# A change to a kernel

A Trainium2 kernel in Tile for eight cores. Each change is traced through the code before it is run; then its result is given, and at the end why.

## The inputs

From the reference program:

~~~python
kernel_name = 'mk_xattn_ffn_d1_seqx_r4_4c352e'
~~~

The reference program's inputs, by name, type and shape, before any split over the cores:

~~~text
x: bfloat16 [4, 512, 512]
ctx_1024: bfloat16 [4, 512, 256]
L0_xattn_Wq: bfloat16 [128, 256]
L0_xattn_bq: bfloat16 [128]
L0_xattn_Wk: bfloat16 [128, 256]
L0_xattn_bk: bfloat16 [128]
L0_ffn_W_up: bfloat16 [512, 512]
L0_ffn_W_down: bfloat16 [512, 512]
L0_ffn_W_gate: bfloat16 [8, 512]
L0_ffn_W_expert: bfloat16 [512, 512]
~~~

## The kernel

This version passes the check below.

~~~python
import concourse.bass as bass
import concourse.tile as tile
from concourse import mybir
from concourse.libnrt import (
    PhysicalAddress,
    get_dma_mask_from_physical,
    logical_to_physical_core_id,
)
BF = mybir.dt.bfloat16
F32 = mybir.dt.float32
ACTF = mybir.ActivationFunctionType
ALU = mybir.AluOpType
AX = mybir.AxisListType
ENG = mybir.EngineType
EPS = 1e-5
def input_shard_spec():
    return {
        "x": (("core_a", "core_b"), "hbm", None),
        "ctx_1024": (("core_a", "core_b"), None, None),
    }
def kernel(tc, ins, outs):
    nc = tc.nc
    ins = {k: v[tuple(slice(None) for _ in v.shape)] for k, v in ins.items()}
    x, ctx = ins["x"], ins["ctx_1024"]
    wq, wk = ins["L0_xattn_Wq"], ins["L0_xattn_Wk"]
    bq, bk = ins["L0_xattn_bq"], ins["L0_xattn_bk"]
    w_up, w_down = ins["L0_ffn_W_up"], ins["L0_ffn_W_down"]
    w_gate, w_exp = ins["L0_ffn_W_gate"], ins["L0_ffn_W_expert"]
    out = outs[0][:, :, :]
    with (
        tc.sbuf_pool(name="work", bufs=1) as wp,
        tc.psum_pool(name="ps_tp", bufs=1) as ptp,
        tc.psum_pool(name="ps_mm", bufs=3) as pmm,
    ):
        PIECES = [(0, 0, 256), (0, 256, 256), (1, 0, 256), (1, 256, 256)]
        recv = [wp.tile([128, 8, n], BF, name=f"recv{i}") for i, (_, _, n) in enumerate(PIECES)]
        osb = wp.tile([128, 2, 512], BF, name="osb")
        ctx_s = wp.tile([128, 4, 256], BF, name="ctx_s")
        ctx_v = ctx[0].rearrange("(t p) c -> p t c", p=128)
        wqk_s = wp.tile([128, 2, 256], BF, name="wqk_s")
        bqk_r = wp.tile([1, 2, 128], BF, name="bqk_r")
        x_s = wp.tile([128, 2, 512], BF, name="x_s")
        wup_s = wp.tile([128, 4, 512], BF, name="wup_s")
        wdn_s = wp.tile([128, 4, 512], BF, name="wdn_s")
        wex_s = wp.tile([128, 4, 512], BF, name="wex_s")
        wg_s = wp.tile([8, 512], BF, name="wg_s")
        ident = wp.tile([128, 128], BF, name="ident")
        warm = wp.tile([128, 512], BF, name="warm")
        nones = wp.tile([128, 128], BF, name="nones")
        one = wp.tile([1, 1], BF, name="one")
        epst = wp.tile([128, 1], F32, name="epst")
        with tc.collective(
            replica_groups=[list(range(8))], shared_outs=[r[:] for r in recv], sems=2 * len(PIECES)
        ) as cc:
          with tc.manual_schedule(engines={ENG.PE, ENG.DVE, ENG.Activation, ENG.Pool}):
            nc.sync.dma_start(out=ctx_s[:, 0:2, :], in_=ctx_v[:, 0:2, :])
            nc.sync.dma_start(out=ctx_s[:, 2:4, :], in_=ctx_v[:, 2:4, :])
            nc.sync.dma_start(out=wqk_s[:, 0, :], in_=wq)
            nc.sync.dma_start(out=wqk_s[:, 1, :], in_=wk)
            nc.sync.dma_start(out=x_s[:], in_=x[0].rearrange("(t p) d -> p t d", p=128))
            nc.sync.dma_start(out=bqk_r[:, 0, :], in_=bq.rearrange("(o p) -> o p", o=1))
            nc.sync.dma_start(out=bqk_r[:, 1, :], in_=bk.rearrange("(o p) -> o p", o=1))
            nc.sync.dma_start(out=wg_s[:], in_=w_gate)
            nc.sync.dma_start(out=wup_s[:], in_=w_up.rearrange("(t p) d -> p t d", p=128))
            nc.sync.dma_start(out=wdn_s[:], in_=w_down.rearrange("(t p) d -> p t d", p=128))
            nc.sync.dma_start(out=wex_s[:], in_=w_exp.rearrange("(t p) d -> p t d", p=128))
            nc.scalar.preload_act_table_set("natural_log_exp_and_others")
            nc.vector.memset(warm[:], 0.0)
            nc.vector.memset(nones[:], -1.0 / 512.0)
            nc.vector.memset(one[:], 1.0)
            nc.vector.memset(epst[:], EPS)
            nc.gpsimd.memset(ident[:], 0.0)
            nc.gpsimd.affine_select(
                out=ident[:], in_=ident[:], compare_op=ALU.not_equal,
                fill=1.0, base=0, pattern=[[-1, 128]], channel_multiplier=1,
            )
            idn = ident[:]
            def fill(n):
                wps = pmm.tile([128, 512], F32, name="wps", tag="mm")
                for i in range(n):
                    nc.tensor.matmul(wps[:], lhsT=warm[:, 0:128], rhs=warm[:], start=True, stop=True)
            fill(4)
            ctxT = wp.tile([128, 2, 512], BF, name="ctxT")
            ctxT_p = [ptp.tile([128, 512], BF, name="ctxT_p", tag="ab"[i]) for i in range(2)]
            wkT_p = ptp.tile([128, 2, 128], BF, name="wkT_p", tag="c")
            wqT_p = ptp.tile([128, 2, 128], BF, name="wqT_p", tag="sm")
            wqkT = wp.tile([128, 2, 2, 128], BF, name="wqkT")
            for t in range(4):
                for cb in range(2):
                    nc.tensor.transpose(ctxT_p[cb][:, t * 128:(t + 1) * 128],
                                        ctx_s[:, t, cb * 128:(cb + 1) * 128], idn)
            for w, p in ((1, wkT_p), (0, wqT_p)):
                for cb in range(2):
                    nc.tensor.transpose(p[:, cb, :], wqk_s[:, w, cb * 128:(cb + 1) * 128], idn)
            nc.vector.tensor_copy(ctxT[:, 0, :], ctxT_p[0][:])
            nc.scalar.copy(ctxT[:, 1, :], ctxT_p[1][:])
            nc.vector.tensor_copy(wqkT[:, 1], wkT_p[:])
            nc.scalar.copy(wqkT[:, 0], wqT_p[:])
            fill(1)
            b_p = ptp.tile([128, 2], F32, name="b_p", tag="d")
            bqk = wp.tile([128, 2], F32, name="bqk")
            st6 = wp.tile([128, 2, 6], F32, name="st6")
            mv = wp.tile([128, 2, 2], F32, name="mv")
            ln1 = wp.tile([128, 2], F32, name="ln1")
            r1 = wp.tile([128, 2], F32, name="r1")
            xn = wp.tile([128, 2, 512], BF, name="xn")
            QT = wp.tile([128, 512], BF, name="QT")
            KT = wp.tile([128, 512], BF, name="KT")
            def proj(w, h, pool, tag):
                p = pool.tile([128, 256], F32, name="qk_p", tag=tag)
                for cb in range(2):
                    nc.tensor.matmul(p[:], lhsT=wqkT[:, w, cb, :], rhs=ctxT[:, cb, h * 256:(h + 1) * 256],
                                     start=cb == 0, stop=cb == 1)
                return p
            k0 = proj(1, 0, pmm, "mm")
            for w in range(2):
                nc.tensor.matmul(b_p[:, w:w + 1], lhsT=bqk_r[:, w, :], rhs=one[:],
                                 start=w == 0, stop=w == 1, skip_group_check=True)
            q0 = proj(0, 0, pmm, "mm")
            k1 = proj(1, 1, pmm, "mm")
            q1 = proj(0, 1, ptp, "c")
            nc.vector.bn_stats(st6[:, 0, :], x_s[:, 0, :])
            nc.vector.tensor_copy(bqk[:], b_p[:])
            nc.scalar.activation(KT[:, 0:256], k0[:], ACTF.Identity, bias=bqk[:, 1:2])
            nc.scalar.activation(KT[:, 256:512], k1[:], ACTF.Identity, bias=bqk[:, 1:2])
            nc.vector.bn_stats(st6[:, 1, :], x_s[:, 1, :])
            nc.vector.tensor_scalar(QT[:, 0:256], q0[:], bqk[:, 0:1], None, op0=ALU.add)
            nc.scalar.activation(QT[:, 256:512], q1[:], ACTF.Identity, bias=bqk[:, 0:1])
            for t in range(2):
                nc.vector.bn_aggr(mv[:, t, :], st6[:, t, :])
            PT = wp.tile([128, 4, 4, 128], BF, name="PT")
            e_ps, pes = {}, {}
            ssum = wp.tile([128, 4], F32, name="ssum")
            rs = wp.tile([128, 4], F32, name="rs")
            def qk(q):
                e_ps[q] = pmm.tile([128, 512], F32, name="e_p", tag="mm")
                nc.tensor.matmul(e_ps[q][:], lhsT=QT[:, q * 128:(q + 1) * 128], rhs=KT[:], start=True, stop=True)
            def rowmax_exp(q):
                nmax = wp.tile([128, 1], F32, name="nmax", bufs=4)
                nc.vector.reduce_max(nmax[:], e_ps[q][:], axis=AX.X, negate=True)
                pes[q] = wp.tile([128, 512], BF, name="pe", bufs=4)
                nc.scalar.activation(pes[q][:], e_ps[q][:], ACTF.Exp, bias=nmax[:], accum_out=ssum[:, q:q + 1])
            def p_tr(q, p):
                for nb in range(4):
                    nc.tensor.transpose(p[:, nb, :], pes[q][:, nb * 128:(nb + 1) * 128], idn)
            xnT = wp.tile([128, 2, 4, 128], BF, name="xnT")
            xsT = wp.tile([128, 4, 256], BF, name="xsT")
            def xT(src, name):
                p = ptp.tile([128, 4, 256], BF, name=name, tag="a")
                for kb in range(4):
                    for t in range(2):
                        nc.tensor.transpose(p[:, kb, t * 128:(t + 1) * 128], src[:, t, kb * 128:(kb + 1) * 128], idn)
                return p
            wupT = wp.tile([128, 4, 512], BF, name="wupT")
            wdnT = wp.tile([128, 4, 512], BF, name="wdnT")
            def wT(ws, h, tag):
                p = (pmm if tag == "mm" else ptp).tile([128, 2, 512], BF, name="wT_p", tag=tag)
                for j in range(2):
                    for ot in range(4):
                        nc.tensor.transpose(p[:, j, ot * 128:(ot + 1) * 128],
                                            ws[:, ot, (h * 2 + j) * 128:(h * 2 + j + 1) * 128], idn)
                return p
            x1T = wp.tile([128, 4, 256], BF, name="x1T")
            x1c = wp.tile([128, 4, 256], BF, name="x1c")
            mub = wp.tile([128, 256], BF, name="mub")
            xps = {}
            xbs = {}
            def attn(q, t):
                if t == 0:
                    xps[q] = pmm.tile([128, 128], F32, name="x1_ps", tag="mm")
                    o = xps[q][:]
                else:
                    if q == 0:
                        xbs[0] = ptp.tile([128, 2, 128], F32, name="xb0", tag="c")
                    elif q == 2:
                        xbs[1] = pmm.tile([128, 2, 128], F32, name="xb1", tag="mm")
                    o = xbs[q // 2][:, q % 2, :]
                for nb in range(4):
                    nc.tensor.matmul(o, lhsT=PT[:, q, nb, :], rhs=xnT[:, t, nb, :], start=nb == 0, stop=nb == 3)
            def resid(q, t):
                src = xps[q][:] if t == 0 else xbs[q // 2][:, q % 2, :]
                lt = slice(t * 128, (t + 1) * 128)
                nc.vector.scalar_tensor_tensor(x1T[:, q, lt], src, rs[:, q:q + 1], xsT[:, q, lt],
                                               op0=ALU.mult, op1=ALU.add)
            xsT_p = xT(x_s, "xsT_p")
            nc.vector.tensor_copy(xsT[:], xsT_p[:])
            qk(0)
            qk(1)
            nc.scalar.activation(ln1[:], mv[:, :, 1], ACTF.Ln, bias=epst[:])
            nc.scalar.activation(r1[:], ln1[:], ACTF.Exp, scale=-0.5)
            nc.gpsimd.tensor_scalar(xn[:, 1, :], x_s[:, 1, :], mv[:, 1, 0:1], r1[:, 1:2],
                                    op0=ALU.subtract, op1=ALU.mult)
            qk(2)
            wgT_p = ptp.tile([128, 4, 8], BF, name="wgT_p", tag="sm")
            for kb in range(4):
                nc.tensor.transpose(wgT_p[:, kb, :], wg_s[:, kb * 128:(kb + 1) * 128], ident[0:8, 0:8])
            wgT = wp.tile([128, 4, 8], BF, name="wgT")
            nc.scalar.copy(wgT[:], wgT_p[:])
            wup0 = wT(wup_s, 0, "b")
            wup1 = wT(wup_s, 1, "d")
            rowmax_exp(0)
            rowmax_exp(1)
            qk(3)
            pt0 = ptp.tile([128, 4, 128], BF, name="pt0", tag="c")
            p_tr(0, pt0)
            rowmax_exp(2)
            rowmax_exp(3)
            pt1 = ptp.tile([128, 4, 128], BF, name="pt1", tag="sm")
            p_tr(1, pt1)
            xnT_p = ptp.tile([128, 2, 4, 128], BF, name="xnT_p", tag="a")
            def xn_tr(t):
                for nb in range(4):
                    nc.tensor.transpose(xnT_p[:, t, nb, :], xn[:, t, nb * 128:(nb + 1) * 128], idn)
            nc.vector.tensor_scalar(xn[:, 0, :], x_s[:, 0, :], mv[:, 0, 0:1], r1[:, 0:1],
                                    op0=ALU.subtract, op1=ALU.mult)
            nc.vector.tensor_copy(PT[:, 0, :, :], pt0[:])
            xn_tr(1)
            xn_tr(0)
            nc.vector.tensor_copy(PT[:, 1, :, :], pt1[:])
            nc.vector.reciprocal(rs[:, 0:2], ssum[:, 0:2])
            pt2 = ptp.tile([128, 4, 128], BF, name="pt2", tag="c")
            p_tr(2, pt2)
            nc.scalar.copy(PT[:, 2, :, :], pt2[:])
            nc.vector.tensor_copy(xnT[:, 0], xnT_p[:, 0])
            nc.vector.reciprocal(rs[:, 2:4], ssum[:, 2:4])
            nc.vector.tensor_copy(xnT[:, 1], xnT_p[:, 1])
            pt3 = ptp.tile([128, 4, 128], BF, name="pt3", tag="sm")
            p_tr(3, pt3)
            nc.scalar.copy(PT[:, 3, :, :], pt3[:])
            for q in range(4):
                attn(q, 0)
                resid(q, 0)
            nc.scalar.copy(wupT[:, 0:2, :], wup0[:])
            nc.scalar.copy(wupT[:, 2:4, :], wup1[:])
            x1_p = ptp.tile([128, 2, 512], BF, name="x1_p", tag="a")
            mu_ps = {}
            def negmean(t, q):
                if q == 0:
                    mu_ps[t] = ptp.tile([128, 128], F32, name="mu_p", tag="sm")
                nc.tensor.matmul(mu_ps[t][:], lhsT=nones[:], rhs=x1T[:, q, t * 128:(t + 1) * 128],
                                 start=q == 0, stop=q == 3)
            def x1_tr(t):
                for q in range(4):
                    nc.tensor.transpose(x1_p[:, t, q * 128:(q + 1) * 128], x1T[:, q, t * 128:(t + 1) * 128], idn)
            attn(0, 1)
            for q in range(4):
                negmean(0, q)
            nc.vector.tensor_tensor(x1c[:, :, 0:128], x1T[:, :, 0:128],
                                    mu_ps[0][:].unsqueeze(1).to_broadcast([128, 4, 128]), op=ALU.add)
            x1_tr(0)
            attn(1, 1)
            attn(2, 1)
            attn(3, 1)
            wdn0 = wT(wdn_s, 0, "b")
            g = wp.tile([128, 2, 4, 128], BF, name="g")
            x1s = wp.tile([128, 2, 512], BF, name="x1s")
            t1 = wp.tile([128, 2, 512], F32, name="t1")
            m2 = wp.tile([128, 2, 2], F32, name="m2")
            s6 = wp.tile([128, 6], F32, name="s6")
            l2 = wp.tile([128, 2], F32, name="l2")
            r2 = wp.tile([128, 2], F32, name="r2")
            top = wp.tile([128, 2, 8], F32, name="top")
            df = wp.tile([128, 2, 2], F32, name="df")
            pr = wp.tile([128, 2, 2], F32, name="pr")
            prs = wp.tile([128, 2], F32, name="prs")
            pri = wp.tile([128, 2], F32, name="pri")
            rw = wp.tile([128, 2, 2], F32, name="rw")
            sc = wp.tile([128, 2], F32, name="sc")
            def ln2_scale(t, eps, scale):
                nc.scalar.activation(l2[:, t:t + 1], m2[:, t, 1:2], ACTF.Ln, bias=eps, scale=scale)
                nc.scalar.activation(r2[:, t:t + 1], l2[:, t:t + 1], ACTF.Exp, scale=-0.5)
            def gate_logits(t):
                lg_p = ptp.tile([128, 8], F32, name="lg_p", tag="dc"[t])
                for kb in range(4):
                    nc.tensor.matmul(lg_p[:], lhsT=x1c[:, kb, t * 128:(t + 1) * 128], rhs=wgT[:, kb, :],
                                     start=kb == 0, stop=kb == 3)
                nc.vector.max(top[:, t, :], lg_p[:])
                nc.vector.tensor_scalar(df[:, t, :], top[:, t, 0:2], top[:, t, 0:1], None, op0=ALU.subtract)
            def gate_exp(t):
                nc.scalar.activation(pr[:, t, :], df[:, t, :], ACTF.Exp, scale=r2[:, t:t + 1],
                                     accum_out=prs[:, t:t + 1])
            def gate_weights(t):
                nc.vector.reciprocal(pri[:, t:t + 1], prs[:, t:t + 1])
                nc.vector.tensor_tensor(pri[:, t:t + 1], pri[:, t:t + 1], r2[:, t:t + 1], op=ALU.mult)
                nc.vector.tensor_scalar(rw[:, t, :], pr[:, t, :], pri[:, t:t + 1], 0.0, op0=ALU.mult, op1=ALU.add,
                                        accum_out=sc[:, t:t + 1])
            def up(t):
                lt = slice(t * 128, (t + 1) * 128)
                z_p = pmm.tile([128, 4, 128], F32, name="z_p", tag="mm")
                for kb in range(4):
                    for ob in range(4):
                        nc.tensor.matmul(z_p[:, ob, :], lhsT=wupT[:, kb, ob * 128:(ob + 1) * 128],
                                         rhs=x1c[:, kb, lt], start=kb == 0 and ob == 0, stop=kb == 3,
                                         skip_group_check=True)
                nc.scalar.activation(g[:, t, :, :], z_p[:], ACTF.Relu)
            ex_ps, dn_ps = {}, {}
            def expert(i):
                t, c0, n = PIECES[i]
                ex_ps[i] = pmm.tile([128, n], F32, name="ex_p", tag="mm")
                for kb in range(4):
                    nc.tensor.matmul(ex_ps[i][:], lhsT=x1c[:, kb, t * 128:(t + 1) * 128], rhs=wex_s[:, kb, c0:c0 + n],
                                     start=kb == 0, stop=kb == 3)
            def down(i):
                t, c0, n = PIECES[i]
                dn_ps[i] = ptp.tile([128, n], F32, name="dn_p", tag=("b", "d")[i % 2])
                for kb in range(4):
                    nc.tensor.matmul(dn_ps[i][:], lhsT=g[:, t, kb, :], rhs=wdnT[:, kb, c0:c0 + n],
                                     start=kb == 0, stop=kb == 3)
            def add_expert(i):
                t, c0, n = PIECES[i]
                nc.vector.scalar_tensor_tensor(t1[:, t, c0:c0 + n], ex_ps[i][:], sc[:, t:t + 1], x1s[:, t, c0:c0 + n],
                                               op0=ALU.mult, op1=ALU.add)
            def add_shared(i):
                t, c0, n = PIECES[i]
                nc.vector.scalar_tensor_tensor(osb[:, t, c0:c0 + n], dn_ps[i][:], r2[:, t:t + 1], t1[:, t, c0:c0 + n],
                                               op0=ALU.mult, op1=ALU.add)
            nc.vector.bn_stats(s6[:], x1_p[:, 0, :])
            nc.vector.bn_aggr(m2[:, 0, :], s6[:])
            for q in range(4):
                resid(q, 1)
            gate_logits(0)
            ln2_scale(0, epst[:], 1.0)
            nc.scalar.copy(wdnT[:, 0:2, :], wdn0[:])
            up(0)
            gate_exp(0)
            gate_weights(0)
            nc.scalar.copy(x1s[:, 0, :], x1_p[:, 0, :])
            for q in range(4):
                negmean(1, q)
            nc.scalar.copy(mub[:, 128:256], mu_ps[1][:])
            x1_tr(1)
            wdn1 = wT(wdn_s, 1, "mm")
            nc.vector.tensor_copy(wdnT[:, 2:4, :], wdn1[:])
            nc.vector.tensor_tensor(x1c[:, :, 128:256], x1T[:, :, 128:256],
                                    mub[:, 128:256].unsqueeze(1).to_broadcast([128, 4, 128]), op=ALU.add)
            expert(0)
            sx = wp.tile([128, 1], F32, name="sx")
            sq = wp.tile([128, 512], BF, name="sq")
            nc.scalar.activation(x1s[:, 1, :], x1_p[:, 1, :], ACTF.Identity, accum_out=sx[:])
            nc.scalar.activation(sq[:], x1_p[:, 1, :], ACTF.Square, scale=-512.0, bias=sx[:], accum_out=m2[:, 1, 1:2])
            ln2_scale(1, epst[:], 1.0 / 512.0 ** 3)
            down(0)
            add_expert(0)
            gate_logits(1)
            add_shared(0)
            gate_exp(1)
            expert(1)
            up(1)
            add_expert(1)
            gate_weights(1)
            down(1)
            add_shared(1)
            expert(2)
            add_expert(2)
            down(2)
            add_shared(2)
            expert(3)
            add_expert(3)
            down(3)
            add_shared(3)
          out_v = out.rearrange("b s d -> (b s) d").rearrange("(r t p) d -> p r t d", r=8, t=2)
          def mask_of(rank, arm):
              chip0 = arm.logical - arm.logical % 8
              src = logical_to_physical_core_id(chip0 + rank, arm.node_id_4)
              dst = logical_to_physical_core_id(chip0, arm.node_id_4)
              return get_dma_mask_from_physical(src, dst), PhysicalAddress.from_phys(dst, node_id=arm.node_id_4)
          def lanes(rank, arm):
              return bin(mask_of(rank, arm)[0]).count("1")
          for arm in tc.SwitchCoreId([ENG.Pool, ENG.SP, ENG.Activation], n=256):
              rank = arm.logical % 8
              if rank == 0:
                  cc.wait_entry_barrier(synchronizes=[r[:] for r in recv])
                  groups = [[r for r in range(1, 8) if (lanes(r, arm) == 16) == near] for near in (True, False)]
                  for i, (t, c0, n) in enumerate(PIECES):
                      if c0 + n == 512:
                          nc.sync.dma_start(out=out_v[:, 0, t, :], in_=osb[:, t, :])
                      for k, group in enumerate(groups):
                          if not group:
                              continue
                          queue = (nc.sync, nc.scalar)[k]
                          cc.wait_inc(cc.sems[2 * i + k], sum(lanes(r, arm) for r in group),
                                      acquire=[recv[i][:, r, :] for r in group])
                          runs = []
                          for r in group:
                              if runs and runs[-1][1] == r:
                                  runs[-1][1] = r + 1
                              else:
                                  runs.append([r, r + 1])
                          for a, b in runs:
                              queue.dma_start(out=out_v[:, a:b, t, c0:c0 + n], in_=recv[i][:, a:b, :])
              else:
                  mask, pa = mask_of(rank, arm)
                  k = 0 if lanes(rank, arm) == 16 else 1
                  for i, (t, c0, n) in enumerate(PIECES):
                      cc.remote_dma(recv[i][:, rank, :], osb[:, t, c0:c0 + n], remote_sem=cc.sems[2 * i + k],
                                    pid=pa.pnc, routing_id=pa.rid, dma_engine_mask=mask)
~~~

## The check

Each version is built for the chip and then run in the instruction-level simulator with its race detector on. The run must end, and the outputs must be finite and agree with the reference within bounds. A version can fail by a data race, a semaphore race, a deadlock, NaN or inf, wrong values, a read of memory that it has not written, or a refusal by the build. The simulator fills memory that was never written with NaN and refuses most reads of bytes that still belong to an earlier tile. Tile gives a tile its slot at its first write; tiles of one tag take their slots in the order in which the code first writes them, while other ready work may be reordered; a deadlock over slots is found when the kernel is built. The race detector takes semaphore waits and drains, with what follows from them, as order. Queue order serves between TensorE's matmuls and transposes, except in the row-tile case below; on another engine it does not order a compute instruction's write after an earlier compute instruction's read, whatever the distance. It also counts as data races, when nothing orders them, two engines on one PSUM bank and 32-partition quadrant, reads included; two matmuls from different row tiles of one tiling mode into one bank and quadrant; and two Pool instructions in which different Q7 cores both read or both write the same 16 partitions, the cores being counted from each operand's start partition. A wait on an engine's compute instruction covers its earlier compute instructions. Most reads of SBUF or PSUM bytes last written under another tensor's name are refused, padding included.

## Change 1, to the kernel above

~~~diff
--- before.py
+++ after.py
@@ -186,8 +186,7 @@
             nc.vector.tensor_copy(xsT[:], xsT_p[:])
             qk(0)
             qk(1)
-            nc.scalar.activation(ln1[:], mv[:, :, 1], ACTF.Ln, bias=epst[:])
-            nc.scalar.activation(r1[:], ln1[:], ACTF.Exp, scale=-0.5)
+            nc.gpsimd.tensor_scalar(r1[:], mv[:, :, 1], EPS, -0.5, op0=ALU.add, op1=ALU.pow)
             nc.gpsimd.tensor_scalar(xn[:, 1, :], x_s[:, 1, :], mv[:, 1, 0:1], r1[:, 1:2],
                                     op0=ALU.subtract, op1=ALU.mult)
             qk(2)
~~~

### Trace

1. The diff has one hunk.
   - Two ScalarE lines go: `ln1 = Ln(mv[:, :, 1] + epst)` and `r1 = Exp(-0.5 * ln1)`.
   - One GpSimd line comes: `nc.gpsimd.tensor_scalar(r1[:], mv[:, :, 1], EPS, -0.5, op0=ALU.add, op1=ALU.pow)`.
   - It touches SBUF tiles `mv` [128,2,2] F32 and `r1` [128,2] F32. `ln1` keeps its `wp.tile` line but loses every accessor. No PSUM bank, explicit semaphore or pool tag changes.

2. Arithmetic. `bn_aggr(mv[:, t, :], st6[:, t, :])` leaves mean in index 0 and variance in index 1, as later uses show: `mv[:, 1, 0:1]` is subtracted and `mv[:, :, 1]` went into the Ln. The old pair gives exp(-0.5·ln(var+1e-5)) = (var+1e-5)^-0.5. The new line adds EPS first and then raises to -0.5. Is the operand order the right way round? In `tensor_scalar(xn, x_s, mean, r1, subtract, mult)` the stream is the left operand of each op, so stream pow -0.5 is the intended direction. For var = 1, both give about 0.999995. The base is at least 1e-5, so no negative base or zero division arises, and the largest result is about 316.

3. Shapes. `mv[:, :, 1]` is [128,2] with step 2 elements (8 bytes); `r1[:]` is [128,2] contiguous. The column for t=0 lands in `r1[:, 0:1]` and that for t=1 in `r1[:, 1:2]`, as before. Both operands are F32, start at partition 0, and dim 0 steps one row. Immediates are fp32.

4. Legality on the engine. Both operands lie in SBUF, so the rule that GpSimd cannot reach PSUM is not met. `tensor_scalar` on `nc.gpsimd` already runs two lines later with the same form. Is `ALU.pow` accepted there? The Trainium skill does not say which ALU ops GpSimd implements. It describes software loops on the Q7 cores, which contain no printed bar to pow. This remains the open point of the change.

5. Writers before reads. `mv` is fully written by the two `bn_aggr` calls on VectorE earlier in program order, t=0 and t=1, index 1 included. The new Pool read is a VectorE-to-Pool dependency, for which Tile emits the wait. The old ScalarE wait on `mv` disappears with its reader. The later Pool read of `mv[:, 1, 0:1]` also comes after those writes.

6. Pool neighbours: memset `ident`, `affine_select`, the new line, then `xn[:, 1, :]`. The last reads `r1[:, 1:2]`, written by the instruction directly before it. Could that be stale? The Trainium skill's GPSIMD page warns that consecutive Pool instructions do not hold back different cores. Here core k writes partitions 16k to 16k+15 of `r1` and the same core reads those partitions, since both operands start at 0. Tile also tracks this read-after-write through its access history, so a dependency is recorded as it is for `ident`. No core crosses another's partitions.

7. The other reader of `r1` is VectorE: `nc.vector.tensor_scalar(xn[:, 0, :], ..., r1[:, 0:1], ...)`. Its producer is now Pool instead of ScalarE, so the tracked wait moves to Pool. Does a cycle appear? Pool waits for `bn_aggr`, which precedes the `xsT` copy on VectorE; VectorE waits for Pool only after four `reduce_max` calls. `xn_tr(1)` waits on Pool's `xn` and then `xn_tr(0)` on VectorE's. Nothing Pool needs lies after those waits, so the chain runs one way.

8. ScalarE after removal: Identity on `QT`, then `copy(wgT)`, then the Exp calls of `rowmax_exp`. None reads `ln1` or `r1`. `epst` is still read by `ln2_scale`. The table set preloaded is still used by later Ln and Exp.

9. `ln1` is declared and never written. A slot comes at first write, so it takes none, and nothing reads unwritten bytes. Its pool has no other tile under that name, so no slot wait hangs on it.

10. Weighing: no value, order or memory fault follows from the printed lines. The riskiest new access is the Pool read of `r1[:, 1:2]`, closed by identical core-to-partition mapping plus the tracked dependency. The residual risk is a build refusal over `pow` on GpSimd. The forecast is a pass.

Verdict before the run: it passes the check (chance of passing: 80 in 100).

### Result

The version was refused by the build.

~~~text
AssertionError: tensor_scalar on nc.gpsimd: op0=add and op1=pow must each be one of bypass, add, subtract, mult, max, min, is_equal, is_gt, is_ge, is_le, is_lt, the Pool engine's TENSOR_SCALAR op set (neuron-cc: NCC_IXCG966 "Instruction engine check failed (Pool)"; a bit-vector op pair is a Vector-engine-only form there, NCC_IBIR766). not_equal and the bit-vector ops run on nc.vector.tensor_scalar; divide, pow, mod and abs_max on neither engine's tensor_scalar
~~~

## Trying a fix

The build refuses the added `nc.gpsimd.tensor_scalar(r1[:], ..., op0=ALU.add, op1=ALU.pow)`: the message bars `pow` on either engine's `tensor_scalar`. Step 4 left this open and step 10 called it residual; moving the line to VectorE would not help. No other printed line uses `pow`. The repair must supply (v + EPS)^-0.5 without the removed ScalarE lines. With a = v + EPS, Newton's step y(1.5 - 0.5·a·y²) needs only `add` and `mult`, both in Pool's set. The seed 2/(1 + a) never exceeds a^-0.5, because 1 + a >= 2·sqrt(a), so every positive a converges from below. One VectorE `reciprocal` forms it, and Pool does the rest. `ln1` serves as scratch and a new tile `nhv` holds -0.5·a.

~~~diff
--- before.py
+++ after.py
@@ -187,5 +187,13 @@
             qk(0)
             qk(1)
-            nc.gpsimd.tensor_scalar(r1[:], mv[:, :, 1], EPS, -0.5, op0=ALU.add, op1=ALU.pow)
+            nhv = wp.tile([128, 2], F32, name="nhv")
+            nc.gpsimd.tensor_scalar(nhv[:], mv[:, :, 1], EPS, -0.5, op0=ALU.add, op1=ALU.mult)
+            nc.gpsimd.tensor_scalar(ln1[:], nhv[:], -1.0, 0.5, op0=ALU.mult, op1=ALU.add)
+            nc.vector.reciprocal(r1[:], ln1[:])
+            for _ in range(8):
+                nc.gpsimd.tensor_tensor(ln1[:], r1[:], r1[:], op=ALU.mult)
+                nc.gpsimd.tensor_tensor(ln1[:], ln1[:], nhv[:], op=ALU.mult)
+                nc.gpsimd.tensor_scalar(ln1[:], ln1[:], 1.5, None, op0=ALU.add)
+                nc.gpsimd.tensor_tensor(r1[:], r1[:], ln1[:], op=ALU.mult)
             nc.gpsimd.tensor_scalar(xn[:, 1, :], x_s[:, 1, :], mv[:, 1, 0:1], r1[:, 1:2],
                                     op0=ALU.subtract, op1=ALU.mult)
~~~

Every Pool op is now `add` or `mult`, so the refusal goes. Eight steps bring the result to fp32 rounding for variances from about 0.01 to 100; a far smaller variance would leave `r1` too low. VectorE waits for two Pool instructions that need only `bn_aggr`, so no cycle forms. Same-partition operands keep each Q7 core on its own data. Remaining risks are the unprinted input scale and the build's view of Pool `tensor_tensor` with `mult`; both look small. Chance of passing: 87 in 100.

The patched version passed the check.

The pass confirms that the refusal is gone and that the values hold on the check's inputs. It does not prove eight steps necessary, nor accuracy at other variances; the version was not run on a chip. The patch cures the fault. It gives up the single Pool instruction: 34 on Pool and one VectorE `reciprocal` now precede Pool's `xn`. "Every Pool op is now `add` or `mult`" is false: `xn[:, 1, :]` still subtracts, and `affine_select` stays.

## Why change 1 failed

The deciding rule comes from the build's message: the accepted ops belong to an instruction form on an engine, and each of the two ops of a Pool `tensor_scalar` is tested by itself. Shapes, values and ordering play no part in the refusal. Before the change the inverse square root ran as two ScalarE activations, Ln and Exp, and the one Pool `tensor_scalar`, the `xn[:, 1, :]` line, used only subtract and mult.

On a chip. The build refuses this version, so no program exists and nothing reaches a chip.

The trace in hindsight. Step 4 went wrong. It asked "Is `ALU.pow` accepted there?" and left the point open; step 10 then forecast a pass, and the verdict put it at 80 in 100. Its evidence, that `tensor_scalar` on `nc.gpsimd` "already runs two lines later with the same form", covers only subtract and mult, and the op is what the build tests. The distance is also miscounted: the `xn[:, 1, :]` line is the very next one, as step 6 says. The compute ops Pool runs elsewhere in the kernel are memset, `affine_select` and that subtract and mult pair; pow occurs nowhere on any engine, so no printed line vouched for it. The old code's Ln and Exp detour on ScalarE for an inverse square root was a hint, though not proof. The accepted set itself appears only in the message.

The arithmetic of step 2, the core mapping of step 6 and the order in step 7 stand, but none bears on this refusal.

To carry over. When a change gives an engine's `tensor_scalar` an ALU op that no line of the passing kernel uses in that form on that engine, treat the op itself as unproven; another op in the same instruction proves only that op.
